# Placement of the attention value products among the key-major score pieces in the tensor engine's issue order

A Trainium2 kernel in raw Bass, reviewed for correctness before it was run.

## The reference

~~~python
import numpy as np
import jax
import jax.numpy as jnp
def _softmax(x, axis=-1):
    return jax.nn.softmax(x, axis=axis)
def _gelu(x):
    return jax.nn.gelu(x, approximate=True)
def _silu(x):
    return jax.nn.silu(x)
def _sigmoid(x):
    return jax.nn.sigmoid(x)
def _layernorm(x, axis=-1, eps=1e-05):
    m = jnp.mean(x, axis=axis, keepdims=True)
    v = jnp.var(x, axis=axis, keepdims=True)
    return (x - m) / jnp.sqrt(v + eps)
def _scatter_add(tgt, idx, src, axis=0):
    return tgt.at[idx].add(src)
def _segment_sum(src, seg, n):
    return jax.ops.segment_sum(src, seg, n)
kernel_name = 'mk_hybrid_d1_jaxref_r8_02cb15'
def setup_inputs(seed: int=0):
    np.random.seed(seed)
    _w = jnp.asarray
    def _L0_attn_a_setup():
        import jax, jax.numpy as jnp
        import numpy as np
        E = 256
        H = 16
        D = E // H
        B = 4
        N = 256
        key = jax.random.key(seed)
        ks = jax.random.split(key, 5)
        scale_qkv = 1.0 / np.sqrt(E)
        scale_fc = 1.0 / np.sqrt(E)
        return {'x': jax.random.normal(ks[0], (B, N, E), dtype=jnp.float32), 'w_qkv': jax.random.uniform(ks[1], (E, E + 2 * D), jnp.float32, -scale_qkv, scale_qkv), 'b_qkv': jax.random.uniform(ks[2], (E + 2 * D,), jnp.float32, -scale_qkv, scale_qkv), 'w_fc': jax.random.uniform(ks[3], (E, E), jnp.float32, -scale_fc, scale_fc), 'b_fc': jax.random.uniform(ks[4], (E,), jnp.float32, -scale_fc, scale_fc)}
    _L0_attn_a_in = _L0_attn_a_setup()
    def _L0_attn_b_setup():
        import jax, jax.numpy as jnp
        import numpy as np
        D_MODEL = 256
        N_HEADS = 16
        HEAD_DIM = D_MODEL // N_HEADS
        B, T = (2, 256)
        def _alibi_bias(n_heads: int, seq_len: int) -> jnp.ndarray:
            exponents = jnp.arange(1, n_heads + 1, dtype=jnp.float32)
            slopes = 0.5 ** (exponents * 8.0 / n_heads)
            pos = jnp.arange(seq_len, dtype=jnp.float32)
            rel = pos[None, :] - pos[:, None]
            bias = slopes[:, None, None] * rel[None]
            causal = pos[None, :] <= pos[:, None]
            return jnp.where(causal[None], bias, -jnp.inf)
        key = jax.random.key(seed)
        ks = jax.random.split(key, 5)
        s = 1.0 / np.sqrt(D_MODEL)
        x = jax.random.normal(ks[0], (B, T, D_MODEL), dtype=jnp.float32)
        Wq = jax.random.uniform(ks[1], (D_MODEL, D_MODEL), jnp.float32, -s, s)
        Wk = jax.random.uniform(ks[2], (D_MODEL, D_MODEL), jnp.float32, -s, s)
        Wv = jax.random.uniform(ks[3], (D_MODEL, D_MODEL), jnp.float32, -s, s)
        Wo = jax.random.uniform(ks[4], (D_MODEL, D_MODEL), jnp.float32, -s, s)
        return {'x': x, 'Wq': Wq, 'Wk': Wk, 'Wv': Wv, 'Wo': Wo}
    _L0_attn_b_in = _L0_attn_b_setup()
    def _L0_ffn_setup():
        import jax, jax.numpy as jnp
        import numpy as np
        B, S, D = (2, 256, 256)
        E = 8
        TOPK = 2
        H_SHARED = 1024
        H_ROUTED = 128
        STD = 0.02
        key = jax.random.key(seed)
        ks = jax.random.split(key, 7)
        return {'x': jax.random.normal(ks[0], (B, S, D), jnp.float32), 'w12': jax.random.normal(ks[1], (E, 2 * H_ROUTED, D), jnp.float32) * STD, 'w3': jax.random.normal(ks[2], (E, D, H_ROUTED), jnp.float32) * STD, 'router_w': jax.random.normal(ks[3], (E, D), jnp.float32) * STD, 'expert_bias': jnp.zeros((E,), jnp.float32), 'sw1': jax.random.normal(ks[4], (H_SHARED, D), jnp.float32) * STD, 'sw2': jax.random.normal(ks[5], (H_SHARED, D), jnp.float32) * STD, 'sw3': jax.random.normal(ks[6], (D, H_SHARED), jnp.float32) * STD}
    _L0_ffn_in = _L0_ffn_setup()
    _d = {'L0_attn_a_x': _L0_attn_a_in['x'], 'L0_attn_a_w_qkv': _L0_attn_a_in['w_qkv'], 'L0_attn_a_b_qkv': _L0_attn_a_in['b_qkv'], 'L0_attn_a_w_fc': _L0_attn_a_in['w_fc'], 'L0_attn_a_b_fc': _L0_attn_a_in['b_fc'], 'L0_attn_b_Wq': _L0_attn_b_in['Wq'], 'L0_attn_b_Wk': _L0_attn_b_in['Wk'], 'L0_attn_b_Wv': _L0_attn_b_in['Wv'], 'L0_attn_b_Wo': _L0_attn_b_in['Wo'], 'L0_ffn_w12': _L0_ffn_in['w12'], 'L0_ffn_w3': _L0_ffn_in['w3'], 'L0_ffn_router_w': _L0_ffn_in['router_w'], 'L0_ffn_expert_bias': _L0_ffn_in['expert_bias'], 'L0_ffn_sw1': _L0_ffn_in['sw1'], 'L0_ffn_sw2': _L0_ffn_in['sw2'], 'L0_ffn_sw3': _L0_ffn_in['sw3']}
    _x0 = _d['L0_attn_a_x']
    _d['L0_attn_a_x'] = jax.random.normal(jax.random.fold_in(jax.random.key(seed), 1), (2, 1024, 256), dtype=_x0.dtype)
    del _x0
    return _d
def reference(L0_attn_a_x, L0_attn_a_w_qkv, L0_attn_a_b_qkv, L0_attn_a_w_fc, L0_attn_a_b_fc, L0_attn_b_Wq, L0_attn_b_Wk, L0_attn_b_Wv, L0_attn_b_Wo, L0_ffn_w12, L0_ffn_w3, L0_ffn_router_w, L0_ffn_expert_bias, L0_ffn_sw1, L0_ffn_sw2, L0_ffn_sw3):
    def _L0_attn_a_ref(x, w_qkv, b_qkv, w_fc, b_fc):
        import jax, jax.numpy as jnp
        import numpy as np
        E = 256
        H = 16
        D = E // H
        B = 4
        N = 256
        b, n, _ = x.shape
        qkv = x @ w_qkv + b_qkv
        q = qkv[..., :E].reshape(b, n, H, D)
        k = qkv[..., E:E + D]
        v = qkv[..., E + D:]
        scores = jnp.einsum('bnhd,bmd->bhnm', q, k) / jnp.sqrt(jnp.float32(D))
        causal = jnp.triu(jnp.ones((n, n), dtype=bool), k=1)
        scores = jnp.where(causal, -jnp.inf, scores)
        attn = jax.nn.softmax(scores, axis=-1)
        out = jnp.einsum('bhnm,bmd->bnhd', attn, v)
        out = out.reshape(b, n, E)
        return out @ w_fc + b_fc
    def _L0_attn_b_ref(x, Wq, Wk, Wv, Wo):
        import jax, jax.numpy as jnp
        import numpy as np
        D_MODEL = 256
        N_HEADS = 16
        HEAD_DIM = D_MODEL // N_HEADS
        B, T = (2, 256)
        def _alibi_bias(n_heads: int, seq_len: int) -> jnp.ndarray:
            exponents = jnp.arange(1, n_heads + 1, dtype=jnp.float32)
            slopes = 0.5 ** (exponents * 8.0 / n_heads)
            pos = jnp.arange(seq_len, dtype=jnp.float32)
            rel = pos[None, :] - pos[:, None]
            bias = slopes[:, None, None] * rel[None]
            causal = pos[None, :] <= pos[:, None]
            return jnp.where(causal[None], bias, -jnp.inf)
        Bsz, Tlen, _ = x.shape
        H, D = (N_HEADS, HEAD_DIM)
        def split_heads(t):
            return t.reshape(Bsz, Tlen, H, D).transpose(0, 2, 1, 3)
        q = split_heads(x @ Wq.T)
        k = split_heads(x @ Wk.T)
        v = split_heads(x @ Wv.T)
        scale = jnp.sqrt(jnp.float32(D))
        scores = jnp.einsum('bhqd,bhkd->bhqk', q, k) / scale
        scores = scores + _alibi_bias(H, Tlen)[None]
        attn = jax.nn.softmax(scores, axis=-1)
        out = jnp.einsum('bhqk,bhkd->bhqd', attn, v)
        out = out.transpose(0, 2, 1, 3).reshape(Bsz, Tlen, H * D)
        return out @ Wo.T
    def _L0_ffn_ref(x, w12, w3, router_w, expert_bias, sw1, sw2, sw3):
        import jax, jax.numpy as jnp
        import numpy as np
        B, S, D = (2, 256, 256)
        E = 8
        TOPK = 2
        H_SHARED = 1024
        H_ROUTED = 128
        STD = 0.02
        b, s, d = x.shape
        g = x @ sw1.T
        u = x @ sw2.T
        shared_out = jax.nn.silu(g) * u @ sw3.T
        scores = jax.nn.sigmoid(x @ router_w.T)
        selection_scores = scores + expert_bias
        _, top_idx = jax.lax.top_k(selection_scores, TOPK)
        top_scores = jnp.take_along_axis(scores, top_idx, axis=-1)
        top_scores = top_scores / (top_scores.sum(-1, keepdims=True) + 1e-09)
        flat_x = x.reshape(-1, d)
        T = flat_x.shape[0]
        flat_idx = top_idx.reshape(T, TOPK)
        flat_sc = top_scores.reshape(T, TOPK)
        combine = jnp.zeros((T, E), x.dtype).at[jnp.arange(T)[:, None], flat_idx].add(flat_sc)
        h12 = jnp.einsum('td,ehd->teh', flat_x, w12)
        h1, h2 = jnp.split(h12, 2, axis=-1)
        h = jax.nn.silu(h1) * h2
        out_e = jnp.einsum('teh,edh->ted', h, w3)
        routed_out = jnp.einsum('ted,te->td', out_e, combine).reshape(b, s, d)
        return shared_out + routed_out
    x = L0_attn_a_x
    x = x + _L0_attn_a_ref(_layernorm(x, axis=-1), L0_attn_a_w_qkv, L0_attn_a_b_qkv, L0_attn_a_w_fc, L0_attn_a_b_fc)
    x = x + _L0_ffn_ref(_layernorm(x, axis=-1), L0_ffn_w12, L0_ffn_w3, L0_ffn_router_w, L0_ffn_expert_bias, L0_ffn_sw1, L0_ffn_sw2, L0_ffn_sw3)
    x = x + _L0_attn_b_ref(_layernorm(x, axis=-1), L0_attn_b_Wq, L0_attn_b_Wk, L0_attn_b_Wv, L0_attn_b_Wo)
    x = x + _L0_ffn_ref(_layernorm(x, axis=-1), L0_ffn_w12, L0_ffn_w3, L0_ffn_router_w, L0_ffn_expert_bias, L0_ffn_sw1, L0_ffn_sw2, L0_ffn_sw3)
    return x
_drawn_inputs = setup_inputs
def setup_inputs(seed=0):
    import zlib
    import numpy as np
    out = dict(_drawn_inputs(seed))
    spreads = {'L0_ffn_expert_bias': (0.0, 0.392)}
    factors = {'L0_ffn_w12': 3.013, 'L0_ffn_w3': 2.742, 'L0_ffn_router_w': 4.367}
    for name, (base, spread) in spreads.items():
        noise = np.random.default_rng([zlib.crc32(name.encode()), seed]).standard_normal(out[name].shape)
        drawn = base * np.exp(spread * noise) if base else spread * noise
        out[name] = jnp.asarray(drawn.astype(out[name].dtype))
    for name, factor in factors.items():
        out[name] = (out[name] * factor).astype(out[name].dtype)
    return out
~~~

## The kernel before

This version passed the check below.

Parts that the change does not touch are left out, as marked.

~~~python
from contextlib import ExitStack
import numpy as np
import concourse.bass as bass
from concourse import mybir
F32 = mybir.dt.float32
F32R = mybir.dt.float32r
BF16 = mybir.dt.bfloat16
U16 = mybir.dt.uint16
U32 = mybir.dt.uint32
ACT = mybir.ActivationFunctionType
ALU = mybir.AluOpType
AX = mybir.AxisListType
NB, N, E = 2, 1024, 256
H, D = 16, 16
P = 128
T = NB * N
TT = T // P
CH = 512
NCH = T // CH
TC = CH // P
KE = E // P
G = H // 4
STEPS = NB * G
QT = N // P
HALF = QT // 2
NEXP = 8
UNITS = 16
FS = UNITS * NCH
EPS = 1e-5
NEG = -1e30
ROWS = 96
ALIBI = 6
PRODUCTS = [(0, 0), (1, 0), (2, 0), (0, 1), (1, 1), (0, 2)]
RUNS = [(0, 3), (3, 5), (5, 6)]
SBANKS = 3
KM_BANKS = (0, 1, 2)
SU_BANKS = (3, 6, 7)
def score_units():
    units = []
    for qt in range(QT):
        if qt >= HALF:
            units += [(qt, 0, j, 1, CH, False) for j in range(4)]
        width = P * (qt % HALF + 1)
        share = min(4, CH // width)
        units += [(qt, qt // HALF, j, share, width, True) for j in range(0, 4, share)]
    return units
SU = score_units()
NSU = len(SU) + 1
QUADS = [(kt, part) for kt in range(QT) for part in range(kt // HALF, 2)]
PIECES = 4 * len(QUADS)
def queries(q):
    kt, part = QUADS[q]
    return max(CH * part, P * kt), CH * (part + 1)
def last_quad(S, q):
    kt, part = QUADS[q]
    same = [n for n, (k, a) in enumerate(QUADS) if a == part and k % 2 == kt % 2]
    at = same.index(q)
    n = len(QUADS) * S + same[at - 1] - (len(QUADS) if at == 0 else 0)
    return n if n >= 0 else None
def units_behind_pieces(lead):
    work = np.array([queries(n // 4)[1] - queries(n // 4)[0] + P for n in range(PIECES)], float)
    at = (np.arange(STEPS)[:, None] + np.cumsum(work)[None, :] / work.sum()).ravel()
    cost = np.array([share * width + P for _, _, _, share, width, _ in SU] + [3 * CH], float)
    through = np.cumsum(cost) / cost.sum()
    behind = [[] for _ in at]
    n = 0
    for s in range(1, STEPS):
        first = max(0.0, s - 1 - lead)
        for u, t in enumerate(first + (s - lead - first) * through):
            while at[n] < t - 1e-9:
                n += 1
            behind[n].append((s, u))
    return behind
UNITS_BEHIND = units_behind_pieces(0.2)
PV_LAG = 2
PV_BEHIND = 1
INVERT_AT, DIVIDE_AT = 20, 33
QKV = [[("kv", 0), ("q", 0), ("q", 1)],
       [("q", 0), ("q", 1), ("k", 0), ("k", 1), ("v", 0), ("v", 1)]]
SPLIT = [3, 4]
def qkv_index(l, c, m):
    return (l and NCH * len(QKV[0])) + len(QKV[l]) * c + m
def split_index(l, c, m):
    return (l and NCH * SPLIT[0]) + SPLIT[l] * c + m
def turns(l, s):
    return (l and len(range(s % SBANKS, STEPS, SBANKS))), s // SBANKS + 1
def wait(eng, sem, count):
    if not isinstance(count, int) or count > 0:
        eng.wait_ge(sem, count)
def split_product(pe, out, terms):
    for n, (lh, ll, rh, rl) in enumerate(terms):
        pe.matmul(out, lh, rh, start=n == 0, stop=False)
        pe.matmul(out, ll, rh, start=False, stop=False)
        last = pe.matmul(out, lh, rl, start=False, stop=n == len(terms) - 1)
    return last
def program(nc, x, w_a, b_a, fc_a, w_b, fc_b, w_units, router, ebias, iota, consts, slopes, krows, out):
    x_v = x.rearrange("b (t p) e -> p (b t) e", p=P)
    out_v = out.rearrange("b (t p) e -> p (b t) e", p=P)
    w_a_v = w_a.rearrange("(k p) m -> p k m", p=P)
    w_b_v = w_b.rearrange("(k p) m -> p k m", p=P)
    router_v = router.rearrange("(k p) m -> p k m", p=P)
    q_parts = [nc.dram_tensor(f"q_parts{l}", (NB, 3, D, H, N), BF16).ap() for l in range(2)]
    inverses = nc.dram_tensor("inverses", (2 * STEPS, 4, N), F32).ap()
    k_parts = [nc.dram_tensor(f"k_parts{l}", (NB, 3, D, (1, H)[l], N), BF16).ap() for l in range(2)]
    with ExitStack() as ctx:
        def sb(name, shape, dt):
            return ctx.enter_context(nc.sbuf_tensor(name, shape, dt))
        def sem(name):
            return ctx.enter_context(nc.semaphore(name))
        xs = sb("xs", [P, TT, E], F32)
        st = sb("st", [P, TT, 6], F32)
        mv = sb("mv", [P, TT, 2], F32)
        ve = sb("ve", [P, TT], F32)
        rstd = sb("rstd", [P, TT], F32)
        zero = sb("zero", [P, 1], F32)
        mhalf = sb("mhalf", [P, TC], F32)
        cst = sb("cst", [P, 3, P], F32)
        ident = cst[:, 0, :]
        cstb = sb("cstb", [P, 3, P], BF16)
        identb, mask_q, mask_k = cstb[:, 0, :], cstb[:, 1, :], cstb[:, 2, :]
        bias_a = sb("bias_a", [P, 3], F32)
        wraw = sb("wraw", [P, KE, 768], F32)
        wp_h, wp_l = (sb(f"wp_{n}", [P, KE, 768], F32R) for n in "hl")
        wfc = sb("wfc", [P, G, E], F32)
        rt_h, rt_l = (sb(f"rt_{n}", [P, KE, P], F32R) for n in "hl")
        vp = sb("vp", [P, TT, H, 32], F32)
        ebb = sb("ebb", [P, NEXP], F32)
        iota8 = sb("iota8", [P, NEXP], F32)
        comb = sb("comb", [P, TT, UNITS], F32)
        mc = sb("mc", [P, 2, 4, QT], F32)
        mab = sb("mab", [P, 2, 2, 4, HALF], F32)
        nmx = sb("nmx", [32, 2, 3, P], BF16)
        nmr = sb("nmr", [32, 2, P], F32)
        sums = sb("sums", [32, 2, P], F32)
        kb = 1024
        size = [32 * kb, 32 * kb, 48 * kb, 8 * kb]
        base = [((nc.sbuf_base + 63) // 64) * 64]
        for n in size:
            base.append(base[-1] + n)
        ctx.enter_context(nc.sbuf_tensor("arena", [P, base[-1] - nc.sbuf_base], mybir.dt.uint8))
        def region(r, plan):
            at, found = base[r], []
            for name, shape, dt in plan:
                found.append(nc.alloc_sbuf_tensor_at(name, shape, dt, offset=at))
                at += int(np.prod(shape[1:])) * (2 if dt == BF16 else 4)
            assert at <= base[r] + size[r], (name, at - base[r])
            return found
        (pt,) = region(0, [("pt", [P, 2, 4, N], F32)])
        xt_h, xt_l = region(0, [(f"xt_{n}", [P, KE, T], F32R) for n in "hl"])
        (ot,) = region(1, [("ot", [P, G, T], F32)])
        yb, yr, hml, sg8, sc, sel, eq0, eq1, top, idx, idf, ssum = region(1, [
            ("yb", [P, 2, CH], F32), ("yr", [P, 2, CH], F32), ("hml", [P, 2, 3, CH], BF16),
            ("sg8", [NEXP, NCH, CH], F32), ("sc", [P, TT, NEXP], F32), ("sel", [P, TT, NEXP], F32),
            ("eq0", [P, TT, NEXP], F32), ("eq1", [P, TT, NEXP], F32), ("top", [P, TT, 8], F32),
            ("idx", [P, TT, 8], U32), ("idf", [P, TT, 2], F32), ("ssum", [P, 2, TT], F32)])
        qs, ks = region(2, [(f"{n}s", [P, SBANKS, 4, N], BF16) for n in "qk"])
        wr, = region(2, [("wr", [P, 2, 768], F32)])
        wu_h, wu_l = (nc.alloc_sbuf_tensor_at(f"wu_{n}", [P, 2, 768], F32R, offset=base[2] + (6 + 6 * m) * kb)
                      for m, n in enumerate("hl"))
        hf, sg = (nc.alloc_sbuf_tensor_at(n, [P, 2, CH], F32, offset=base[2] + (18 + 4 * m) * kb)
                  for m, n in enumerate(("hf", "sg")))
        hh, hl = (nc.alloc_sbuf_tensor_at(n, [P, 2, CH], F32R, offset=base[2] + (26 + 4 * m) * kb)
                  for m, n in enumerate(("hh", "hl")))
        (xn,) = region(3, [("xn", [P, 2, TC, E], F32)])
        ou, inv = region(3, [("ou", [P, N], F32), ("inv", [P, N], F32)])
        st_ps = [ctx.enter_context(nc.psum_tensor(f"st_ps{n}", [P, N], F32)) for n in range(2)]
        o_ps = ctx.enter_context(nc.psum_tensor("o_ps", [P, N], F32))
        su_ps = [ctx.enter_context(nc.psum_tensor(f"su_ps{n}", [P, CH], F32)) for n in range(2)]
        bank = [st_ps[0][:, 0:CH], st_ps[0][:, CH:N], st_ps[1][:, 0:CH], st_ps[1][:, CH:N],
                o_ps[:, 0:CH], o_ps[:, CH:N], su_ps[0][:, :], su_ps[1][:, :]]
        x_in = [sem(f"x_in{c}") for c in range(NCH)]
        const_in, wraw_in, wfc_in, unit_in = sem("const_in"), sem("wraw_in"), sem("wfc_in"), [sem("unit_in0"), sem("unit_in1")]
        const_ready, w_split, unit_split, ones_set = sem("const_ready"), sem("w_split"), sem("unit_split"), sem("ones_set")
        ln_stats, ln_aggr, ln_var, ln_rstd, xn_done = (sem(n) for n in ("ln_stats", "ln_aggr", "ln_var", "ln_rstd", "xn_done"))
        tr_done, xth_done, xtl_done = sem("tr_done"), sem("xth_done"), sem("xtl_done")
        qkv_done, evac_done, vt_done, vc_done = sem("qkv_done"), sem("evac_done"), sem("vt_done"), sem("vc_done")
        part_step, parts_done, parts_out = sem("part_step"), sem("parts_done"), [sem("parts_out0"), sem("parts_out1")]
        stk_in = [sem(f"stk_in{n}") for n in range(SBANKS)]
        max_in = [sem(f"max_in{n}") for n in range(SBANKS)]
        keys_in = [sem("keys_in0"), sem("keys_in1")]
        su_ready, su_used, mc_done, nm_step, nm_done = (sem(n) for n in ("su_ready", "su_used", "mc_done", "nm_step", "nm_done"))
        st_ready, p_ready, pv_done, ou_done, inv_done, ot_done = (
            sem(n) for n in ("st_ready", "p_ready", "pv_done", "ou_done", "inv_done", "ot_done"))
        sums_in, inv_out, inv_in = sem("sums_in"), sem("inv_out"), sem("inv_in")
        fc_done, fc_added = sem("fc_done"), sem("fc_added")
        rt_done, sig_done, rtt_done, rt_used, rt_step, comb_done = (
            sem(n) for n in ("rt_done", "sig_done", "rtt_done", "rt_used", "rt_step", "comb_done"))
        g_ready, u_ready, silu_done, h_done, hh_done, hl_done, down_done, added = (
            sem(n) for n in ("g_ready", "u_ready", "silu_done", "h_done", "hh_done", "hl_done", "down_done", "added"))
        out_sent = sem("out_sent")
        def step_no(l, s):
            return STEPS * l + s
        def stk_count(l, s):
            before, own = turns(l, s)
            return 16 * (len(RUNS) * before + (len(RUNS), 2 * len(RUNS) + 1)[l] * own)
        def max_count(l, s):
            before, own = turns(l, s)
            return 16 * 3 * (before + own)
        def batch_parts_out(l, b):
            return 16 * split_index(l, NCH // NB * (b + 1), 0) // 2
        block = ctx.enter_context(nc.Block())
        @block.sync
        def _(sp):
            for c in range(NCH):
                sp.dma_start(xs[:, TC * c:TC * c + TC, :], x_v[:, TC * c:TC * c + TC, :]).then_inc(x_in[c], 16)
                if c == 0:
                    sp.dma_start(cst[:, :, :], consts).then_inc(const_in, 16)
                    sp.dma_start(wraw[:, :, 0:3 * P], w_a_v).then_inc(wraw_in, 16)
            sp.dma_start(bias_a[:, :], b_a).then_inc(const_in, 16)
            sp.dma_start(ebb[:, :], ebias.partition_broadcast(P)).then_inc(const_in, 16)
            sp.dma_start(iota8[:, :], iota).then_inc(const_in, 16)
            sp.dma_start(wfc[:, :, :], fc_a).then_inc(wfc_in, 16)
            sp.wait_ge(w_split, 2)
            sp.dma_start(wraw[:, :, 0:P], router_v).then_inc(wraw_in, 16)
            sp.wait_ge(w_split, 4)
            sp.dma_start(wraw[:, :, :], w_b_v).then_inc(wraw_in, 16)
            def send_parts(l, c):
                for m in range(SPLIT[l]):
                    kind, mt = QKV[l][m]
                    n = split_index(l, c, m)
                    sp.wait_ge(parts_done, n + 1)
                    parts = q_parts if kind == "q" else k_parts
                    b, late = divmod(c, NCH // NB)
                    dst = parts[l][b].rearrange("t d h n -> (d h) t n")
                    rows = D if kind == "kv" else P
                    sp.dma_start(dst[rows * mt:rows * mt + rows, :, CH * late:CH * late + CH],
                                 hml[0:rows, n % 2, :, :]).then_inc(parts_out[n % 2], 16)
            def load_stack(l, s):
                b, g = divmod(s, G)
                r = s % SBANKS
                if s >= SBANKS:
                    sp.wait_ge(st_ready, PIECES * (step_no(l, s - SBANKS) + 1))
                for first, end in RUNS:
                    for stack, parts in ((qs, q_parts), (ks, k_parts))[:1 + l]:
                        if parts is q_parts:
                            src = parts[l][b, 0:end - first, :, 4 * g:4 * g + 4, :]
                        else:
                            pk = PRODUCTS[first][1]
                            src = parts[l][b, pk:pk + 1, :, 4 * g:4 * g + 4, :].to_broadcast([end - first, D, 4, N])
                        sp.dma_start(stack[D * first:D * end, r, :, :], src).then_inc(stk_in[r], 16)
                if l:
                    sp.dma_start(qs[ROWS:ROWS + ALIBI, r, :, :].bitcast(U16),
                                 slopes[:, 4 * g:4 * g + 4, :]).then_inc(stk_in[r], 16)
            def load_key_rows():
                sp.dma_start(ks[ROWS:ROWS + ALIBI + 3, :, :, :].rearrange("p r j n -> p (r j) n").bitcast(U16),
                             krows.unsqueeze(1).to_broadcast([ALIBI + 3, 4 * SBANKS, N])).then_inc(keys_in[0], 16)
            def load_keys(b):
                for first, end in RUNS:
                    pk = PRODUCTS[first][1]
                    sp.dma_start(ks[D * first:D * end, b, 0, :],
                                 k_parts[0][b, pk:pk + 1, :, 0, :].to_broadcast([end - first, D, N])).then_inc(keys_in[b], 16)
                sp.dma_start(ks[ROWS:ROWS + 3, b, 0, :].bitcast(U16), krows[ALIBI:, :]).then_inc(keys_in[b], 16)
            def send_maxima(l, s):
                r, S = s % SBANKS, step_no(l, s)
                sp.wait_ge(nm_done, S + 1)
                for part in range(3):
                    row = ROWS + l * ALIBI + part
                    sp.dma_start(qs[row:row + 1, r, :, :], nmx[:, S % 2, part, :]).then_inc(max_in[r], 16)
            def gather_sums(S):
                sp.wait_ge(ou_done, S + 1)
                sp.dma_start(sums[:, 0, :], ou[D:P:32, :]).then_inc(sums_in, 16)
            def spread_inverses(S):
                sp.wait_ge(inv_done, S + 1)
                sp.dma_start(inverses[S], sums[:, 1, :]).then_inc(inv_out, 16)
                sp.wait_ge(inv_out, 16 * (S + 1))
                for j in range(4):
                    sp.dma_start(inv[32 * j:32 * j + 32, :], inverses[S, j].partition_broadcast(32)).then_inc(inv_in, 16)
            def attention(l):
                if l:
                    sp.wait_ge(added, TC * FS)
                    load_key_rows()
                ahead = 0
                for b in range(NB):
                    for c in range(NCH // NB * b, NCH // NB * (b + 1)):
                        send_parts(l, c)
                        if b:
# ... lines 277 to 358 left out
        def _(pe):
# ... lines 360 to 420 left out
            def transpose_maxima(l, s):
                S = step_no(l, s)
# ... lines 423 to 440 left out
            def values(l, s, q):
                S = step_no(l, s)
# ... lines 443 to 453 left out
            def attention(l):
# ... lines 455 to 461 left out
                for n in range(PIECES * STEPS):
                    s, piece = divmod(n, PIECES)
                    q, j = divmod(piece, 4)
                    key_major(l, s, q, j)
                    if j == PV_BEHIND and n // 4 >= PV_LAG:
                        values(l, *divmod(n // 4 - PV_LAG, len(QUADS)))
                    for ahead, u in UNITS_BEHIND[n]:
# ... lines 469 to 550 left out
        def _(act):
# ... lines 552 to 574 left out
            def attention(l):
# ... lines 576 to 579 left out
                for s in range(STEPS):
                    S = step_no(l, s)
# ... lines 582 to 624 left out
        def _(dve):
# ... lines 626 to 678 left out
            def maximum(l, s, u):
                qt, half, j0, share, width, _ = SU[u]
                S = step_no(l, s)
# ... lines 682 to 689 left out
            def maxima_parts(l, s):
                S = step_no(l, s)
# ... lines 692 to 832 left out
def kernel(**inputs):
# ... lines 834 to 868 left out
    args = [nc.dram_tensor(k, v.shape, mybir.dt.from_np(v.dtype), kind="ExternalInput").ap() for k, v in arrays.items()]
    args.append(nc.dram_tensor("out_dram", (NB, N, E), F32, kind="ExternalOutput").ap())
# ... lines 871 to 874 left out
~~~

## The change

The attention loop on the tensor engine interleaves key-major score pieces, value products that lag two quads behind, and the row-maximum score units of a later step. This version issues each lagged value product after the third piece of a quad instead of the second. One more score product then stands ahead of it. Lag, banks, buffers and semaphore totals stay as they were.

~~~diff
--- before.py
+++ after.py
@@ -72,9 +72,9 @@
             behind[n].append((s, u))
     return behind
 UNITS_BEHIND = units_behind_pieces(0.2)
 PV_LAG = 2
-PV_BEHIND = 1
+PV_BEHIND = 2
 INVERT_AT, DIVIDE_AT = 20, 33
 QKV = [[("kv", 0), ("q", 0), ("q", 1)],
        [("q", 0), ("q", 1), ("k", 0), ("k", 1), ("v", 0), ("v", 1)]]
 SPLIT = [3, 4]
~~~

## The check

The check is the build for the chip, then a run in the instruction-level simulator with its race detector on. The run must end, and the outputs must be finite and agree with the reference within bounds. The ways it can end:

A. it passes
B. a data race: two accesses to the same memory (SBUF, PSUM or DRAM) that nothing orders, a PSUM bank conflict among them
C. a semaphore race: a wait that different increments can meet, or an increment or clear that is not ordered with a wait and can change what the wait sees
D. deadlock or hang: instructions wait on each other for ever, whether the build finds the cycle, the simulator stops, or the run times out
E. NaN or inf turns up in an output or on the way
F. wrong values: finite, but they differ from the reference by more than the check allows
G. a read of memory that was never written or still holds another tile's data, or an access out of bounds
H. the build refuses the kernel: no space, an operand or instruction that the hardware rules do not allow, or a check of the builder such as low-precision accumulation
I. the chip stops the program with an error

## The review, before the run

The edit changes only `if j == PV_BEHIND and n // 4 >= PV_LAG`. Each value product in the loop moves one piece later in PE order. Its operands, its count and its order among the other value products do not change. The risk is therefore a wait cycle, or an ordering that existed only through the old position. The bodies of `key_major`, `values` and the ACT loop are not shown, so their waits are inferred from the helpers.

**P buffer `pt` (two kt parities, four heads).** ACT writes it, `values` reads it, and `last_quad` gives the quad whose `pv_done` ACT needs before overwriting. `QUADS` has 12 entries:
- Part 0 even is 0, 4 and part 0 odd is 2, 6.
- Part 1 even is 1, 5, 8, 10 and part 1 odd is 3, 7, 9, 11.

The shortest reuse distance is two quads, at 9 after 7, 10 after 8 and 11 after 9. `last_quad` does not depend on `PV_BEHIND`, so a later read is still waited for.

**Cycle between PE and ACT.** `KM_BANKS = (0, 1, 2)`, so piece n needs piece n-3 evacuated. For a distance-two quad q, ACT cannot start piece 4q until `values(q-2)` completes.
- That product now follows piece 4q+2, which needs ACT to have finished piece 4q-1, the last of quad q-1.
- Quad q-1 needs at most `values(q-3)`, issued four pieces earlier.
- The chain closes without a cycle. A value of 3 would need piece 4q finished and would deadlock, so 2 is the last legal value.
- ACT loses some overlap here, which costs time only.

**Step boundary and `o_ps`.** The last quad's product of a step now follows piece 6 of the next step, which needs ACT through piece 3.
- The next step's quad 0 product follows piece 10 and must wait for `ou_done`.
- If ACT evacuates, it must do so after its exponential 3 and no later than after exponential 10. Any natural quad boundary (before piece 4 or 8) fits.
- An evacuation placed before exponential 3 would hang now and not before. That is the one hidden place that could break.

**Units and DVE.** Units behind a j = 1 piece now precede the product. From the costs in `units_behind_pieces`, units through 13 rather than 12 precede the previous step's final product.
- With three `SU_BANKS`, unit 13 needs DVE past unit 10.
- `INVERT_AT` = 20 and `DIVIDE_AT` = 33 come well after that, so their waits on sums and inverses are met.
- If DVE evacuates `o_ps`, it must do so after unit 10 and before about unit 18.

**Stack reuse.** `load_stack` waits on `st_ready` at `PIECES * (step + 1)`. That counts score pieces, which are unmoved.

**Start and tail.** `n // 4 >= PV_LAG` skips the first two quads for any j. The loop still leaves exactly the last two quads for the drain after it. Each quad has a j of 2, so no product is dropped or doubled.

**PSUM.** Score pieces use banks 0–2, units use 3, 6 and 7, and values use 4 and 5. The accumulation order inside 4 and 5 is the same, so start flags and has-written state behave as before. The Trainium skill's "PSUM — Partial Sum Buffer" page says a bank shared by two engines must be ordered by a semaphore; here that rests on semaphores such as `ou_done`, counted by step, and `p_ready`, counted by piece.

**Semaphore races.** Increments on `pv_done`, `st_ready` and `su_ready` keep their producer and order. Only the interleaving between different semaphores changes.

**Numerics, shapes, space, uninitialised reads.** The same instructions run on the same operands, so results should be identical.

Least trusted: the hidden `o_ps` evacuation point, because the new position consumes the last piece of slack in the three score banks.

Chances: A 0.87, B 0.02, C 0.01, D 0.08, E 0.003, F 0.01, G 0.004, H 0.002, I 0.001.

Forecast: A.

## The result

The version passed the check.

## An earlier try

An earlier version of this change deadlocked:

~~~text
DeadlockException: Deadlock detected!
simulate(): machine quiescent with 65 timeline(s) still parked — deadlock:
  core 0 I-10617: parked on SemWait { wait: SyncWait { sync_type: semaphore, id: 137, ant_name: Some("su_ready"), wait_mode: sem_ge_imm, wait_value: Some(81), wait_reg: None }, receive_overhead_ns: 7 }
  core 0 I-10619: parked on DeviceAcquire { device: Engine { engine: DVE, component: WAIT_STAGE }, role: OTHER, parts: DeviceParts { mask: 65535, mode: 0 } }
  core 0 I-10621: parked on DeviceAcquire { device: Engine { engine: DVE, component: WAIT_STAGE }, role: OTHER, parts: DeviceParts { mask: 65535, mode: 0 } }
  core 0 I-10623: parked on DeviceAcquire { device: Engine { engine: DVE, component: WAIT_STAGE }, role: OTHER, parts: DeviceParts { mask: 65535, mode: 0 } }
  core 0 I-10625: parked on DeviceAcquire { device: Engine { engine: DVE, component: WAIT_STAGE }, role: OTHER, parts: DeviceParts { mask: 65535, mode: 0 } }
  core 0 I-10627: parked on DeviceAcquire { device: Engine { engine: DVE, component: WAIT_STAGE }, role: OTHER, parts: DeviceParts { mask: 65535, mode: 0 } }
[cut]
~~~

From that version to this one:

~~~diff
--- before.py
+++ after.py
@@ -67,19 +67,19 @@
     for s in range(1, STEPS):
         first = max(0.0, s - 1 - lead)
         for u, t in enumerate(first + (s - lead - first) * through):
             while at[n] < t - 1e-9:
                 n += 1
             behind[n].append((s, u))
     return behind
 UNITS_BEHIND = units_behind_pieces(0.2)
 PV_LAG = 2
-PV_BEHIND = 3
+PV_BEHIND = 2
 INVERT_AT, DIVIDE_AT = 20, 33
 QKV = [[("kv", 0), ("q", 0), ("q", 1)],
        [("q", 0), ("q", 1), ("k", 0), ("k", 1), ("v", 0), ("v", 1)]]
 SPLIT = [3, 4]
 def qkv_index(l, c, m):
     return (l and NCH * len(QKV[0])) + len(QKV[l]) * c + m
 def split_index(l, c, m):
     return (l and NCH * SPLIT[0]) + SPLIT[l] * c + m
 def turns(l, s):
~~~

## Why

The printed code and the earlier try together pin the margin. In iteration n the tensor engine issues `key_major(l, s, q, j)`. When `j == PV_BEHIND` it then issues the value product of quad `n // 4 - PV_LAG`, and after that the score units of `UNITS_BEHIND[n]`.

**The probability buffer `pt`.** `last_quad` names the quad whose product must finish before a slot is written again. `QUADS` has 12 entries. The part 1 chains are 1, 5, 8, 10 and 3, 7, 9, 11; the part 0 chains are 0, 4 and 2, 6. The first reuse at distance two is quad 9, which waits for quad 7.

**The slip: `PV_BEHIND = 3`.**
- Apart from the units between the pieces, tensor-engine order at step 0 is pieces 36, 37, 38, 39, then `values` of quad 7 (iteration 39, 9 - 2 = 7), then the units behind 39.
- `KM_BANKS = (0, 1, 2)` gives three score banks, so piece 39 takes the bank of piece 36 and needs its exponential done.
- In scalar-engine order, the exponential of piece 36 opens quad 9 and needs the product of quad 7.
- That product stands behind piece 39. The tensor engine waits at 39 for the scalar engine, which waits for a product the tensor engine has not reached.

**The tool's number fits.** `SU` has 11 units for the first four query tiles and 27 for the last four, so `NSU` is 39. From `units_behind_pieces(0.2)`, step 1's units all fall behind pieces up to 35. Units 0 and 1 of step 2 fall behind pieces 36 and 37. Unit 2 (0.8773) falls behind piece 39, because piece 38 ends at 0.875. If each unit adds one to `su_ready`, and step 0's 39 units are issued ahead of the loop in lines left out, a tensor engine stuck at piece 39 has given 39 + 39 + 2 = 80. The vector engine is parked on `su_ready` with `wait_value: Some(81)`, the next unit. It is a victim of the cycle, not a member.

**Why 2 holds.** `values` of quad 7 now follows piece 38, which needs the exponential of piece 35. That belongs to quad 8, which needs only quad 5, whose product follows piece 30. In general the product of q-2 needs exponentials through quad q-1. Those need at most the product of q-3, issued four pieces earlier. Every edge of this chain points back.

**The step boundary in `o_ps`.** The last quad's product follows piece 6 of the next step, and quad 0's product follows piece 10. Units through 13, instead of 12, now precede the former. An evacuation too early on its engine would have closed a cycle through `pv_done`. The pass shows that the placement in the left-out lines lies inside the window.

**Counts and coverage.** Each quad has a j of 2, and the test `n // 4 >= PV_LAG` does not depend on j. The same products are issued in the same order, so `pv_done` counts mean what they did. The sums into `o_ps` keep their order, which fits the passing check.

**Not settled.** The parked tensor-engine and scalar-engine lines are cut, so the cycle is reconstructed from order and counts. The bodies of `key_major`, `values` and the scalar-engine loop are left out; the waits inside them are inferred from the helpers and the outcomes. `PV_BEHIND = 2` with a different `PV_LAG` or a different number of score banks is not run. Whether the move saves time is not shown.

## On a chip

The pass shows that the waits close and that the race detector found no unordered access, but it gives no measured time for the later products. The Trainium skill's "PSUM — Partial Sum Buffer" page says overlapping accesses by two engines to one bank and quadrant raise an error on the chip, so the same semaphore order must hold there. Nothing shown reports a chip run.

## The review in hindsight

The review was right, and the deciding step was the cycle check: the product "now follows piece 4q+2, which needs ACT to have finished piece 4q-1, the last of quad q-1." It also stated that "A value of 3 would need piece 4q finished and would deadlock", which agrees with the earlier try. Its distance-two reuses (9 after 7, 10 after 8, 11 after 9) are the ones that matter, and its count of units through 13 is correct.

One sentence is loose: "An evacuation placed before exponential 3 would hang now and not before." With the old value the last product followed piece 5, which needs the exponential of piece 2. An evacuation on the scalar engine ahead of exponential 2 would therefore have hung in both versions. On that engine only a place between exponentials 2 and 3 is newly unsafe; on the vector engine, by the same unit counts, it would be a place between units 9 and 10. So the passing old version had already ruled out most of that doubt.

## What to carry to other kernels

When a consumer is moved later in one engine's in-order stream, compare the number of items issued ahead of it with the number of banks those items rotate through. Here three banks let the product stand behind the third piece of a quad, and one piece later the run deadlocked. Find the shortest buffer reuse distance over all chains, since longer ones hide the limit until a later trip. In a deadlock report, count out the awaited value: the parked engine shown may only be waiting behind the cycle.
